# A change to a kernel

A Trainium2 kernel in Tile. Each change is traced through the code before it is run; then its result is given, and at the end why.

## The reference

~~~python
import numpy as np
import jax
import jax.numpy as jnp
def _softmax(x, axis=-1):
    return jax.nn.softmax(x, axis=axis)
def _gelu(x):
    return jax.nn.gelu(x, approximate=True)
def _silu(x):
    return jax.nn.silu(x)
def _sigmoid(x):
    return jax.nn.sigmoid(x)
def _layernorm(x, axis=-1, eps=1e-05):
    m = jnp.mean(x, axis=axis, keepdims=True)
    v = jnp.var(x, axis=axis, keepdims=True)
    return (x - m) / jnp.sqrt(v + eps)
def _scatter_add(tgt, idx, src, axis=0):
    return tgt.at[idx].add(src)
def _segment_sum(src, seg, n):
    return jax.ops.segment_sum(src, seg, n)
kernel_name = 'mk_gnn_preln_d2_gnn_r16_5e939a'
def setup_inputs(seed: int=0):
    np.random.seed(seed)
    _w = jnp.asarray
    def _rec_inputs():
        import jax
        import jax.numpy as jnp
        _gk = jax.random.key(seed)
        x = -0.0003713 + 1 * jax.random.normal(jax.random.fold_in(_gk, 1), (6250, 256), jnp.float32)
        _s = jax.random.randint(jax.random.fold_in(_gk, 2), (50000,), 0, 6250, jnp.int32)
        _d = jax.random.randint(jax.random.fold_in(_gk, 3), (50000,), 0, 6250, jnp.int32)
        _loop = jnp.arange(6250, dtype=jnp.int32)
        src = jnp.concatenate([_s, _d, _loop])
        dst = jnp.concatenate([_d, _s, _loop])
        _o = jnp.argsort(dst, stable=True)
        src = src[_o]
        dst = dst[_o]
        edge_type_8 = jax.random.randint(jax.random.fold_in(_gk, 13), (106250,), 0, 8, jnp.int32)
        return (x, src, dst, edge_type_8)
    x, src, dst, edge_type_8 = _rec_inputs()
    def _L0_gnn_setup():
        import jax, jax.numpy as jnp
        import numpy as np
        N, E, D, R, L = (3125, 15625, 256, 8, 3)
        key = jax.random.key(seed)
        k = jax.random.split(key, 7)
        scale = 1.0 / np.sqrt(D)
        x = jax.random.normal(k[0], (N, D), dtype=jnp.float32)
        edge_index = jax.random.randint(k[1], (2, E), 0, N, dtype=jnp.int64)
        edge_type = jax.random.randint(k[2], (E,), 0, R, dtype=jnp.int64)
        W_rel = jax.random.normal(k[3], (L, R, D, D), dtype=jnp.float32) * scale
        W_root = jax.random.normal(k[4], (L, D, D), dtype=jnp.float32) * scale
        bias = jax.random.normal(k[5], (L, D), dtype=jnp.float32) * 0.02
        return {'x': x, 'edge_index': edge_index, 'edge_type': edge_type, 'W_rel': W_rel, 'W_root': W_root, 'bias': bias}
    _L0_gnn_all = _L0_gnn_setup()
    _L0_gnn_in = {k: v for k, v in _L0_gnn_all.items() if k in ('W_rel', 'W_root', 'bias')}
    del _L0_gnn_all
    def _L1_gnn_setup():
        import jax, jax.numpy as jnp
        import numpy as np
        N_NODES = 6250
        N_EDGES = 200000
        IN_F = 256
        OUT_F = 256
        NEG_SLOPE = 0.2
        key = jax.random.key(seed)
        ks = jax.random.split(key, 8)
        x = jax.random.normal(ks[0], (N_NODES, IN_F), dtype=jnp.float32)
        Wv = jax.random.normal(ks[1], (IN_F, OUT_F), dtype=jnp.float32) / np.sqrt(IN_F)
        bv = jnp.zeros((OUT_F,), dtype=jnp.float32)
        wq = jax.random.normal(ks[2], (OUT_F,), dtype=jnp.float32) / np.sqrt(OUT_F)
        bq = jnp.zeros((), dtype=jnp.float32)
        wk = jax.random.normal(ks[3], (OUT_F,), dtype=jnp.float32) / np.sqrt(OUT_F)
        bk = jnp.zeros((), dtype=jnp.float32)
        src = jax.random.randint(ks[4], (N_EDGES,), 0, N_NODES, dtype=jnp.int32)
        dst = jax.random.randint(ks[5], (N_EDGES,), 0, N_NODES, dtype=jnp.int32)
        return {'x': x, 'Wv': Wv, 'bv': bv, 'wq': wq, 'bq': bq, 'wk': wk, 'bk': bk, 'src': src, 'dst': dst}
    _L1_gnn_all = _L1_gnn_setup()
    _L1_gnn_in = {k: v for k, v in _L1_gnn_all.items() if k in ('Wv', 'bv', 'wq', 'bq', 'wk', 'bk')}
    del _L1_gnn_all
    return {'x': x, 'src': src, 'dst': dst, 'edge_type_8': edge_type_8, 'L0_gnn_W_rel': _L0_gnn_in['W_rel'], 'L0_gnn_W_root': _L0_gnn_in['W_root'], 'L0_gnn_bias': _L0_gnn_in['bias'], 'L1_gnn_Wv': _L1_gnn_in['Wv'], 'L1_gnn_bv': _L1_gnn_in['bv'], 'L1_gnn_wq': _L1_gnn_in['wq'], 'L1_gnn_bq': _L1_gnn_in['bq'], 'L1_gnn_wk': _L1_gnn_in['wk'], 'L1_gnn_bk': _L1_gnn_in['bk']}
def reference(x, src, dst, edge_type_8, L0_gnn_W_rel, L0_gnn_W_root, L0_gnn_bias, L1_gnn_Wv, L1_gnn_bv, L1_gnn_wq, L1_gnn_bq, L1_gnn_wk, L1_gnn_bk):
    import jax
    import jax.numpy as jnp
    def _L0_gnn_ref(x, edge_index, edge_type, W_rel, W_root, bias):
        import jax, jax.numpy as jnp
        import numpy as np
        N, E, D, R, L = (3125, 15625, 256, 8, 3)
        src, dst = (edge_index[0], edge_index[1])
        n_layers = W_rel.shape[0]
        for l in range(n_layers):
            xr = jnp.einsum('nd,rde->rne', x, W_rel[l])
            msg = xr[edge_type, src]
            agg = jax.ops.segment_sum(msg, dst, num_segments=x.shape[0])
            x = jax.nn.relu(agg + x @ W_root[l] + bias[l])
        return x
    def _L1_gnn_ref(x, Wv, bv, wq, bq, wk, bk, src, dst):
        import jax, jax.numpy as jnp
        import numpy as np
        N_NODES = 6250
        N_EDGES = 200000
        IN_F = 256
        OUT_F = 256
        NEG_SLOPE = 0.2
        n = x.shape[0]
        h = x @ Wv + bv
        q = h @ wq + bq
        k = h @ wk + bk
        e = q[src] + k[dst]
        c = jnp.where(e > 0, e, NEG_SLOPE * e)
        m = jax.ops.segment_max(c, dst, num_segments=n)
        ex = jnp.exp(c - m[dst])
        s = jax.ops.segment_sum(ex, dst, num_segments=n)
        attn = ex / s[dst]
        msg = h[src] * attn[:, None]
        out = jax.ops.segment_sum(msg, dst, num_segments=n)
        return out
    edge_index = jnp.stack([src, dst])
    h = jnp.maximum(_layernorm(x, axis=-1), 0.0)
    x = x + _L0_gnn_ref(h, edge_index, edge_type_8, L0_gnn_W_rel, L0_gnn_W_root, L0_gnn_bias)
    h = jnp.maximum(_layernorm(x, axis=-1), 0.0)
    x = x + _L1_gnn_ref(h, L1_gnn_Wv, L1_gnn_bv, L1_gnn_wq, L1_gnn_bq, L1_gnn_wk, L1_gnn_bk, src, dst)
    return x
_drawn_inputs = setup_inputs
def setup_inputs(seed=0):
    import zlib
    import numpy as np
    out = dict(_drawn_inputs(seed))
    spreads = {'L1_gnn_bv': (0.0, 0.8)}
    factors = {'L0_gnn_bias': 8.0, 'L1_gnn_Wv': 4.965, 'L1_gnn_wq': 8.0, 'L1_gnn_wk': 8.0}
    for name, (base, spread) in spreads.items():
        noise = np.random.default_rng([zlib.crc32(name.encode()), seed]).standard_normal(out[name].shape)
        drawn = base * np.exp(spread * noise) if base else spread * noise
        out[name] = jnp.asarray(drawn.astype(out[name].dtype))
    for name, factor in factors.items():
        out[name] = (out[name] * factor).astype(out[name].dtype)
    return out
~~~

## The kernel

This version passes the check below. Parts that the changes do not touch are left out, as marked.

~~~python
import math
from contextlib import ExitStack
import concourse.bass as bass
import concourse.tile as tile
from concourse import mybir
from concourse.bass import ds
from concourse.masks import make_identity
from concourse._compat import with_exitstack
F32 = mybir.dt.float32
BF16 = mybir.dt.bfloat16
I32 = mybir.dt.int32
AF = mybir.ActivationFunctionType
ALU = mybir.AluOpType
AX = mybir.AxisListType
PSUM = bass.MemoryType.PSUM
DRAM = bass.MemoryType.DRAM
P = 128
KS = 19
NO_NODE = 1 << 20
MASKED = -1.0e30
FLOOR = -1.0e29
# ... lines 22 to 27 stand in the diff
def node_ranges(n: int, mean: float) -> list[tuple[int, int]]:
    wander = math.sqrt(mean - 1.0) / mean**1.5
    out = []
    for k in range(n):
# ... lines 32 to 38 stand in the diff
    tc: tile.TileContext,
    x: bass.AP,
    src: bass.AP,
    dst: bass.AP,
    edge_type: bass.AP,
# ... lines 44 to 53 left out
):
    nc = tc.nc
    N, D = x.shape
    E = src.shape[0]
    L, R = w_rel.shape[0], w_rel.shape[1]
    KH = D // P
    NT = -(-N // P)
    BP = -(-E // (P * KS))
    EP = BP * KS
    NB = P * BP
    HX = D + 1
# ... lines 65 to 67 left out
    consts = ctx.enter_context(tc.tile_pool(name="consts", bufs=1))
    dram = ctx.enter_context(tc.tile_pool(name="dram", bufs=1, space=DRAM))
    accp = ctx.enter_context(tc.tile_pool(name="accp", bufs=1))
    ident = consts.tile([P, P], F32)
# ... lines 72 to 75 left out
    eps = consts.tile([P, 1], F32)
# ... lines 77 to 79 left out
    hx = dram.tile([N, HX], F32)
# ... lines 81 to 84 left out
    with tc.tile_pool(name="prep", bufs=1) as prep, \
            tc.tile_pool(name="prep_ps", bufs=1, space=PSUM) as prep_ps:
# ... lines 87 to 118 left out
        ends = prep.tile([P, NT], F32)
        up = prep.tile([P, BP], F32)
        down = prep.tile([P, BP], F32)
        for t_, base, step, n, mult in ((begins, 0, P, NT, 0), (ends, P, P, NT, 0),
                                        (up, 1, 1, BP, BP), (down, NB, -1, BP, -BP)):
# ... lines 124 to 128 left out
        has = prep.tile(shape, F32)
# ... lines 130 to 154 left out
    def windows(body):
        nc.vector.tensor_copy(first, first0)
        with tc.For_i(0, span, P):
            with tc.tile_pool(name="ewp", bufs=4) as ewp:
# ... lines 159 to 167 left out
    def gather(to: bass.AP, table: bass.AP, index: bass.AP):
        nc.gpsimd.indirect_dma_start(
            out=to, out_offset=None, in_=table,
            in_offset=bass.IndirectOffsetOnAxis(ap=index, axis=0))
# ... lines 172 to 174 left out
        xt = pool.tile([P, 4, D], F32, name="xt")
# ... lines 176 to 185 left out
        mv = pool.tile([P, 4, 2], F32, name="mv")
        for i in range(n):
            st = pool.tile([P, 6], F32, name="st")
            nc.vector.bn_stats(st, xt[:, i, :])
            nc.vector.bn_aggr(mv[:, i, :], st)
        rstd = pool.tile([P, 4], F32, name="rstd")
# ... lines 192 to 199 left out
        pt = ps_pool.tile([P, KH, P], F32, name="pt", bufs=2)
# ... lines 201 to 205 left out
    with tc.tile_pool(name="weights", bufs=2) as wp:
        def load_weights(l: int):
            wr = wp.tile([P, KH, R, D], F32, name="wr")
# ... lines 209 to 211 left out
            wo = wp.tile([P, KH, D], F32, name="wo")
            nc.sync.dma_start(wo, w_root[l].rearrange("(k p) e -> p k e", p=P))
            bb = wp.tile([P, D], F32, name="bb")
# ... lines 215 to 230 left out
            po = ps_pool.tile([P, D], F32, name="po", bufs=2)
# ... lines 232 to 234 left out
        weights = load_weights(0)
# ... lines 236 to 242 left out
        for l in range(L):
# ... lines 244 to 260 left out
            if l + 1 < L:
                with tc.tile_pool(name="tw", bufs=3) as tw, \
                        tc.tile_pool(name="tps", bufs=2, space=PSUM) as tps:
                    for t in range(NT):
                        transform(tw, tps, t, relu_t(tw, tps, acc[:, t, :]), weights)
    att = ctx.enter_context(tc.tile_pool(name="att", bufs=1))
    wv_s = att.tile([P, KH, D], F32)
    nc.sync.dma_start(wv_s, wv.rearrange("(k p) e -> p k e", p=P))
    bv_s = att.tile([P, D], F32)
    wq_s = att.tile([P, D], F32)
    wk_s = att.tile([P, D], F32)
    for to, of in ((bv_s, bv), (wq_s, wq), (wk_s, wk)):
        nc.sync.dma_start(to, rows_bcast(of, D))
    bq_s = att.tile([P, 1], F32)
    bk_s = att.tile([P, 1], F32)
    for to, of in ((bq_s, bq), (bk_s, bk)):
        nc.sync.dma_start(to, rows_bcast(of, 1))
    k_n = att.tile([P, NT], F32)
# ... lines 279 to 284 left out
    with tc.tile_pool(name="hw", bufs=3) as hw, \
            tc.tile_pool(name="hps", bufs=2, space=PSUM) as hps:
# ... lines 287 to 298 left out
                row = hw.tile([P, HX], F32, name="row")
                nc.vector.tensor_add(row[:, :D], ps, bv_s)
                scr = hw.tile([P, D], F32, name="scr")
                qk = hw.tile([P, 2], F32, name="qk")
# ... lines 303 to 308 left out
    with tc.tile_pool(name="aw", bufs=2) as aw, \
            tc.tile_pool(name="aps", bufs=2, space=PSUM) as aps:
        chunks = [list(range(g, min(g + 4, KS))) for g in range(0, KS, 4)]
        def attend(t: int, ew, local):
# ... lines 313 to 315 left out
            qm = aw.tile(by_edge, F32, name="qm")
# ... lines 317 to 323 left out
                pq = aps.tile([P, 4, P], F32, name="pq", bufs=3)
# ... lines 325 to 332 left out
            sm = aw.tile([P, 5], F32, name="sm")
# ... lines 334 to 342 left out
            po = aps.tile([P, D], F32, name="po")
            for js in chunks:
# ... lines 345 to 347 left out
                ex = aw.tile([P, 4, P], F32, name="ex", bufs=3)
# ... lines 349 to 389 left out
):
    nc = tc.nc
    N, D = x.shape
    E = src.shape[0]
    L, R = w_rel.shape[0], w_rel.shape[1]
    KH = D // P
    HX = D + 1
# ... lines 397 to 409 stand in the diff
    def rows(t: int) -> int:
        return min(P, N - t * P)
    keep = ctx.enter_context(tc.tile_pool(name="keep", bufs=1))
    dram = ctx.enter_context(tc.tile_pool(name="tables", bufs=1, space=DRAM))
    ident = keep.tile([P, P], F32)
    make_identity(nc, ident)
    eps = keep.tile([P, 1], F32)
    nc.vector.memset(eps, EPS)
    tab = [dram.tile([N + P, 3 * D], BF16, name=f"tab{i}") for i in range(L)]
    hx = dram.tile([N + P, HX], F32, name="hx")
    xa = dram.tile([N + P, D], F32, name="xa")
    src_t = keep.tile([P, NB * P], I32)
    seg = keep.tile([P, NC], F32)
    seg_p = keep.tile([P, NW], F32)
    loc = keep.tile([P, NC], F32)
    loc_p = keep.tile([P, NW], F32)
    base = keep.tile([1, NW], F32)
    base_i = keep.tile([1, NW], I32)
    last_i = keep.tile([P, 1], I32)
# ... lines 429 to 436 stand in the diff
            s = prep.tile([P, NB, P], I32, name=name)
            nb = NC // P
            full = (E - shift) // P - nb * P
            rest = (E - shift) - (nb * P + full) * P
            nc.gpsimd.memset(s[:, nb, :], fill)
            at = a.offset + shift
# ... lines 443 to 449 left out
        dst_r = load_edges("dst_r", dst, NO_NODE, 0, nc.sync)
        typ_r = load_edges("typ_r", edge_type, 0, 0, nc.scalar)
        nxt_r = load_edges("nxt_r", dst, NO_NODE, 1, nc.sync)
        src_r = load_edges("src_r", src, 0, 0, nc.scalar)
        seg_f = prep.tile([P, NB * P], F32)
        nc.vector.scalar_tensor_tensor(seg_f, dst_r, float(R), typ_r, op0=ALU.mult, op1=ALU.add)
# ... lines 456 to 459 left out
        def turned(name: str, a: bass.AP, to: bass.AP | None = None):
            if to is None:
                to = prep.tile([P, NB * P], F32, name=name)
            for g in range(0, NB, 4):
                n = min(4, NB - g)
                pt = prep_ps.tile([P, 4, P], F32, name="turn", bufs=3)
                for i in range(n):
                    nc.tensor.transpose(pt[:, i, :], a[:, (g + i) * P:(g + i + 1) * P], ident)
                nc.vector.tensor_copy(to[:, g * P:(g + n) * P],
                                      pt[:, :n, :].rearrange("p b e -> p (b e)"))
            return to
        dst_t = turned("dst_t", dst_f)
        seg_t = turned("seg_t", seg_f)
        turned("src_t", src_f, src_t)
        front = prep.tile([1, NW], F32)
# ... lines 475 to 484 stand in the diff
        b_ps = prep_ps.tile([P, NW], F32)
        nc.tensor.matmul(b_ps, ones, base, start=True, stop=True)
        base_b = prep.tile([P, NW], F32)
        nc.vector.tensor_copy(base_b, b_ps)
        seg_b = prep.tile([P, NW], F32)
# ... lines 490 to 496 stand in the diff
                nc.gpsimd.memset(lows[n][:, k:k + 1], float(R * lo))
                nc.gpsimd.memset(wides[n][:, k:k + 1], float(R * (hi - lo)))
        over = prep.tile([P, NC], F32)
        for (at, l_v, n), (_, d_v, _), (_, sg_v, _), (_, st_v, _), (_, o_v, _) in zip(
                by_window(loc), by_window(dst_t), by_window(seg), by_window(seg_t),
                by_window(over)):
            shape = [P, at.stop - at.start, n]
            nc.vector.tensor_tensor(l_v, d_v, base_b[:, at].unsqueeze(2).to_broadcast(shape),
                                    ALU.subtract)
            nc.vector.tensor_tensor(sg_v, st_v, seg_b[:, at].unsqueeze(2).to_broadcast(shape),
                                    ALU.subtract)
            nc.vector.tensor_tensor(sg_v, sg_v, lows[n].unsqueeze(1).to_broadcast(shape),
                                    ALU.subtract)
            nc.vector.tensor_tensor(o_v, sg_v, wides[n].unsqueeze(1).to_broadcast(shape),
# ... lines 511 to 523 stand in the diff
        nc.vector.tensor_scalar(scr[:, :full], seg[:, :full], -1.0, -0.5,
                                op0=ALU.mult, op1=ALU.add)
        nc.vector.tensor_reduce(viol[:, 1:2], scr[:, :full], AX.X, ALU.max)
        if rest:
            nc.vector.tensor_copy(viol[:rest, 2:3], over[:rest, full:full + 1])
            nc.vector.tensor_scalar(viol[:rest, 3:4], seg[:rest, full:full + 1], -1.0, -0.5,
                                    op0=ALU.mult, op1=ALU.add)
# ... lines 531 to 536 stand in the diff
        nc.vector.tensor_scalar_add(viol[0:1, 5:6], viol[0:1, 5:6], 0.5)
        nc.vector.tensor_sub(row[:, :NW - 1], base[:, 1:], base[:, :NW - 1])
        nc.vector.tensor_reduce(viol[0:1, 6:7], row[:, :NW - 1], AX.X, ALU.max)
        nc.vector.tensor_scalar_add(viol[0:1, 6:7], viol[0:1, 6:7], -(P + 0.5))
# ... lines 541 to 547 stand in the diff
        bad = prep.tile([P, 1], F32)
        nc.vector.tensor_reduce(bad, viol, AX.X, ALU.max)
        bad_ps = prep_ps.tile([P, P], F32)
        nc.tensor.transpose(bad_ps, bad.to_broadcast([P, P]), ident)
        bad_m = prep.tile([1, 1], F32)
        nc.vector.tensor_reduce(bad_m, bad_ps[0:1, :], AX.X, ALU.max)
# ... lines 554 to 559 left out
        nc.vector.tensor_add(lane, lane, base_b[:, NW - 1:NW])
        nc.vector.tensor_copy(last_i, lane)
        nc.vector.tensor_scalar_min(lane, lane, float(N - 1))
        nc.vector.tensor_copy(last_c, lane)
    def split(hml: bass.AP, v: bass.AP, work: bass.AP, first: str):
        nc.scalar.activation(hml[:, 0, :], v, AF.Relu if first == "relu" else AF.Copy)
# ... lines 566 to 580 stand in the diff
        nc.gpsimd.memset(zero, 0.0)
        nc.scalar.dma_start(tab[0][N:N + P, :], zero)
        for ts in groups:
            n = len(ts)
            xt = nw.tile([P, 4, D], F32, name="xt")
# ... lines 586 to 594 left out
            mv, rstd = statistics(nw, xt, n)
# ... lines 596 to 600 left out
            hml = nw.tile([P, 4, 3, D], BF16, name="hml")
# ... lines 602 to 613 left out
    def ordered_path():
        cst = path.enter_context(tc.tile_pool(name="cst", bufs=1))
        cps = path.enter_context(tc.tile_pool(name="cps", bufs=1, space=PSUM))
        up_s = cst.tile([P, WMAX], F32)
        nc.gpsimd.iota(up_s, pattern=[[1, WMAX]], base=0, channel_multiplier=0,
                       allow_small_or_imprecise_dtypes=True)
# ... lines 620 to 625 stand in the diff
                out=to, out_offset=None, in_=table[:N, :],
                in_offset=bass.IndirectOffsetOnAxis(ap=index, axis=0))
        def at_base(t: int, after: bass.AP):
            first = bs.tile([1, 1], I32, name="first")
            nc.vector.scalar_tensor_tensor(first, after[0:1, 0:1], 0.0, base[:, t:t + 1],
                                           op0=ALU.mult, op1=ALU.add)
            return nc.sync.value_load(first[0:1, 0:1], min_val=0,
                                      max_val=N - P if t < NW - 1 else N - 1)
        with ExitStack() as s:
            s.enter_context(tc.manual_schedule())
            wp = s.enter_context(tc.tile_pool(name="weights", bufs=2))
            mp = s.enter_context(tc.tile_pool(name="msgs", bufs=36))
            op = s.enter_context(tc.tile_pool(name="hots", bufs=10))
            ap_ = s.enter_context(tc.tile_pool(name="aggs", bufs=2))
            rp = s.enter_context(tc.tile_pool(name="rows", bufs=2))
            one = s.enter_context(tc.tile_pool(name="ones", bufs=1))
            gps = s.enter_context(tc.tile_pool(name="gps", bufs=5, space=PSUM))
# ... lines 643 to 654 stand in the diff
                wr = wp.tile([P, KH, R, D], F32, name="wr")
                for k in range(KH):
                    nc.scalar.dma_start(
                        wr[:, k], w_rel[l, :, k * P:(k + 1) * P, :].rearrange("r p e -> p r e"))
                wo = wp.tile([P, KH, D], F32, name="wo")
                nc.scalar.dma_start(wo, w_root[l].rearrange("(k p) e -> p k e", p=P))
                bb = wp.tile([P, D], F32, name="bb")
                nc.scalar.dma_start(bb, rows_bcast(bias[l], D))
# ... lines 663 to 678 stand in the diff
                        nc.tensor.matmul(pt[:, k, :], xt[:, i, k * P:(k + 1) * P], ident_b,
                                         start=(k == 0 and i == 0), stop=(k == KH - 1 and i == 2),
                                         skip_group_check=True)
                x_t = rp.tile([P, KH, P], F32, name="x_t")
# ... lines 683 to 689 stand in the diff
                for i in range(parts):
# ... lines 691 to 746 stand in the diff
            for l in range(L):
                nxt = load_weights(l + 1) if l + 1 < L else load_head()
                hots: list[tuple[bass.AP, bass.AP | None]] = []
                def make_hot(i: int):
                    t, k = order[i]
# ... lines 752 to 756 left out
                    lo, hi = ranges[sizes[t]][k]
                    hot = op.tile([P, WMAX], BF16, name="hot")
                    nc.vector.tensor_scalar(hot[:, :R * (hi - lo)], up[:, :R * (hi - lo)],
                                            seg[:, i:i + 1], None, op0=ALU.is_equal)
                    hots.append((hot, hot_p))
                for i in range(AHEAD):
# ... lines 763 to 769 stand in the diff
                    halves = [b for b in range(2) if R * lo < (b + 1) * SEG // 2
                              and R * hi > b * SEG // 2]
                    if k == 0:
                        banks = [None, None]
                        begun = [False, False]
                        ag = ap_.tile([P, KH, R, P], F32, name="ag")
                    for b in halves:
                        if banks[b] is None:
                            banks[b] = [gps.tile([P, SEG // 2], F32, name="bank")
                                        for _ in range(KH)]
                    def add(msg, hot, lo: int, hi: int):
# ... lines 781 to 783 left out
                        for h in range(KH):
                            for s_ in range(3):
                                w = msg[:, s_, h * P:(h + 1) * P]
                                for a, z, b in cuts:
                                    nc.tensor.matmul(
# ... lines 789 to 791 left out
                                        skip_group_check=True)
# ... lines 793 to 795 left out
                    gather(msg.rearrange("p s d -> p (s d)"), tab[l], src_t[:, i:i + 1])
                    if i + AHEAD < len(order):
                        make_hot(i + AHEAD)
                    hot, hot_p = hots[i]
                    if hot_p is not None:
# ... lines 801 to 820 stand in the diff
                weights = nxt
        with ExitStack() as s:
            mp = s.enter_context(tc.tile_pool(name="heads", bufs=48))
            ep = s.enter_context(tc.tile_pool(name="edges", bufs=6))
            cp = s.enter_context(tc.tile_pool(name="logits", bufs=2))
            rp = s.enter_context(tc.tile_pool(name="rows2", bufs=2))
            aps = s.enter_context(tc.tile_pool(name="aps", bufs=1, space=PSUM))
# ... lines 828 to 834 stand in the diff
                    msg = mp.tile([P, HX], F32, name="head")
                    gather(msg, hx, src_t[:, c:c + 1])
                    refs.append((msg, loc[:, c:c + 1]))
# ... lines 838 to 845 stand in the diff
                for g, js in enumerate(chunks):
# ... lines 847 to 898 stand in the diff
            ordered_path()
    with cmp.Else():
        with ExitStack() as path:
            general_path(path, tc, x, src, dst, edge_type, w_rel, w_root, bias, wv, bv, wq, bq,
                         wk, bk, out)
_INS = ["x", "src", "dst", "edge_type_8", "L0_gnn_W_rel", "L0_gnn_W_root", "L0_gnn_bias",
        "L1_gnn_Wv", "L1_gnn_bv", "L1_gnn_wq", "L1_gnn_bq", "L1_gnn_wk", "L1_gnn_bk"]
def kernel(**inputs):
# ... lines 907 to 913 left out
    for name in _INS:
# ... lines 915 to 918 left out
        args.append(nc.dram_tensor(f"in_{name}_dram", a.shape, _mybir.dt.from_np(a.dtype),
# ... lines 920 to 926 left out
~~~

## The check

Each version is built for the chip and then run in the instruction-level simulator with its race detector on. The run must end, and the outputs must be finite and agree with the reference within bounds. A version can fail by a data race, a semaphore race, a deadlock, NaN or inf, wrong values, a read of memory that it has not written, or a refusal by the build. The simulator fills memory that was never written with NaN and refuses most reads of bytes that still belong to an earlier tile. Tile gives a tile its slot at its first write; tiles of one tag take their slots in the order in which the code first writes them, while other ready work may be reordered; a deadlock over slots is found when the kernel is built. The race detector takes semaphore waits and drains, with what follows from them, as order. Queue order serves between TensorE's matmuls and transposes, except in the row-tile case below; on another engine it does not order a compute instruction's write after an earlier compute instruction's read, whatever the distance. It also counts as data races, when nothing orders them, two engines on one PSUM bank and 32-partition quadrant, reads included; two matmuls from different row tiles of one tiling mode into one bank and quadrant; and two Pool instructions in which different Q7 cores both read or both write the same 16 partitions, the cores being counted from each operand's start partition. A wait on an engine's compute instruction covers its earlier compute instructions. Most reads of SBUF or PSUM bytes last written under another tensor's name are refused, padding included.

## Change 1, to the kernel above

~~~diff
--- before.py
+++ after.py
@@ -22,6 +22,7 @@
 EPS = 1e-5
 SLOPE = 0.2
 CW = 15
+LAST = 5
 SPREAD = 4.5
 def rows_bcast(src: bass.AP, n: int) -> bass.AP:
     return bass.AP(tensor=src.tensor, offset=src.offset, ap=[[0, P], [1, n]])
@@ -32,7 +33,8 @@
         a, b = P * k, P * (k + 1) - 1
         lo = math.floor(a / mean - SPREAD * wander * math.sqrt(a) - 1)
         hi = math.ceil(b / mean + SPREAD * wander * math.sqrt(b) + 2)
-        out.append((max(lo, 0) if k else 0, min(hi, P) if k < n - 1 else P))
+        out.append((max(lo, 0) if k else 0, min(hi, P)))
+    out[-1] = (out[-1][0], P if out[-1][1] > P // 2 else P // 2)
     return out
 def general_path(
     ctx: ExitStack,
@@ -397,13 +399,14 @@
     NT = -(-N // P)
     NC = -(-E // P)
     NB = -(-NC // P)
-    NW = -(-NC // CW)
-    NLONG = NC - NW * (CW - 1)
-    NS = NW - NLONG
-    CL = NLONG * CW
-    sizes = [CW] * NLONG + [CW - 1] * NS
+    NW = -(-(NC - LAST) // CW) + 1
+    NLONG = NC - LAST - (NW - 1) * (CW - 1)
+    NS = NW - 1 - NLONG
+    runs = [(0, NLONG, 0, CW), (NLONG, NS, NLONG * CW, CW - 1), (NW - 1, 1, NC - LAST, LAST)]
+    sizes = [k for _, n, _, k in runs for _ in range(n)]
     first_c = [sum(sizes[:t]) for t in range(NW)]
-    ranges = {n: node_ranges(n, E / N) for n in (CW, CW - 1)}
+    ranges = {k: node_ranges(k, E / N) for k in (CW, CW - 1, LAST)}
+    spans = {k: ranges[k][-1][1] for k in ranges}
     SEG = R * P
     WMAX = R * max(b - a for n in ranges for a, b in ranges[n])
     groups = [list(range(g, min(g + 4, NT))) for g in range(0, NT, 4)]
@@ -429,8 +432,12 @@
     last_c = keep.tile([P, 1], I32)
     bad_i = keep.tile([1, 1], I32)
     def by_window(a: bass.AP):
-        return ((slice(0, NLONG), a[:, :CL].rearrange("p (t k) -> p t k", k=CW), CW),
-                (slice(NLONG, NW), a[:, CL:NC].rearrange("p (t k) -> p t k", k=CW - 1), CW - 1))
+        return [(slice(w, w + n), a[:, c:c + n * k].rearrange("p (t k) -> p t k", k=k), k)
+                for w, n, c, k in runs]
+    def in_front(a: bass.AP):
+        for w, n, c, k in runs:
+            i = 0 if w else 1
+            yield (slice(w + i, w + n), a[:, c - 1 + i * k:c + (n - 1) * k:k])
     with tc.tile_pool(name="prep", bufs=1) as prep, \
             tc.tile_pool(name="prep_ps", bufs=1, space=PSUM) as prep_ps:
         def load_edges(name: str, a: bass.AP, fill: int, shift: int, eng):
@@ -475,10 +482,8 @@
         nc.vector.memset(front[:, 0:1], -1.0)
         for at, view, k in by_window(dst_t):
             nc.vector.tensor_copy(base[:, at], view[0:1, :, 0])
-        nc.vector.tensor_copy(front[:, 1:NLONG + 1],
-                              dst_t[0:1, CW - 1:CL:CW])
-        nc.vector.tensor_copy(front[:, NLONG + 1:NW],
-                              dst_t[0:1, CL + CW - 2:NC - (CW - 1):CW - 1])
+        for at, view in in_front(dst_t):
+            nc.vector.tensor_copy(front[:, at], view[0:1, :])
         nc.vector.tensor_copy(base_i, base)
         ones = prep.tile([1, P], F32)
         nc.vector.memset(ones, 1.0)
@@ -490,7 +495,7 @@
         nc.vector.tensor_scalar_mul(seg_b, b_ps, float(R))
         lows = {}
         wides = {}
-        for n in (CW, CW - 1):
+        for n in ranges:
             lows[n] = prep.tile([P, n], F32, name=f"lows{n}")
             wides[n] = prep.tile([P, n], F32, name=f"wides{n}")
             for k, (lo, hi) in enumerate(ranges[n]):
@@ -511,13 +516,11 @@
                                     ALU.subtract)
         for to, of, b in ((loc_p, dst_t, base_b), (seg_p, seg_t, seg_b)):
             nc.vector.memset(to[:, 0:1], -1.0)
-            nc.vector.tensor_tensor(to[:, 1:NLONG + 1], of[:, CW - 1:CL:CW],
-                                    b[:, 1:NLONG + 1], ALU.subtract)
-            nc.vector.tensor_tensor(to[:, NLONG + 1:NW], of[:, CL + CW - 2:NC - (CW - 1):CW - 1],
-                                    b[:, NLONG + 1:NW], ALU.subtract)
+            for at, view in in_front(of):
+                nc.vector.tensor_tensor(to[:, at], view, b[:, at], ALU.subtract)
         full = E // P
         rest = E - full * P
-        viol = prep.tile([P, 8], F32)
+        viol = prep.tile([P, 9], F32)
         nc.vector.memset(viol, -1.0)
         scr = prep.tile([P, NB * P], F32)
         nc.vector.tensor_reduce(viol[:, 0:1], over[:, :full], AX.X, ALU.max)
@@ -531,6 +534,9 @@
         nc.vector.tensor_tensor(scr, dst_r, nxt_r, ALU.subtract)
         nc.vector.tensor_reduce(viol[:, 4:5], scr, AX.X, ALU.max)
         nc.vector.tensor_scalar_add(viol[:, 4:5], viol[:, 4:5], -0.5)
+        nc.vector.scalar_tensor_tensor(scr, nxt_r, float(N), dst_r, op0=ALU.min, op1=ALU.subtract)
+        nc.vector.tensor_reduce(viol[:, 8:9], scr, AX.X, ALU.max)
+        nc.vector.tensor_scalar_add(viol[:, 8:9], viol[:, 8:9], -1.5)
         row = prep.tile([1, NW], F32)
         nc.vector.tensor_sub(row, front, base)
         nc.vector.tensor_reduce(viol[0:1, 5:6], row, AX.X, ALU.max)
@@ -541,7 +547,8 @@
         ends = prep.tile([1, 4], F32)
         nc.vector.tensor_scalar_add(ends[:, 0:1], base[:, 0:1], -0.5)
         nc.vector.tensor_scalar_add(ends[:, 1:2], base[:, NW - 2:NW - 1], float(P - N) - 0.5)
-        nc.vector.tensor_scalar(ends[:, 2:3], base[:, NW - 1:NW], -1.0, float(N - P) - 0.5,
+        nc.vector.tensor_scalar(ends[:, 2:3], base[:, NW - 1:NW], -1.0,
+                                float(N - spans[LAST]) - 0.5,
                                 op0=ALU.mult, op1=ALU.add)
         nc.vector.tensor_scalar_add(ends[:, 3:4], base[:, NW - 1:NW], float(1 - N) - 0.5)
         nc.vector.tensor_reduce(viol[0:1, 7:8], ends, AX.X, ALU.max)
@@ -566,15 +573,15 @@
         nc.vector.scalar_tensor_tensor(work, v, 0.0, hml[:, 0, :], op0=ALU.max, op1=ALU.subtract)
         nc.scalar.copy(hml[:, 1, :], work)
         nc.vector.tensor_sub(hml[:, 2, :], work, hml[:, 1, :])
-    def statistics(pool, xt: bass.AP, n: int):
+    def statistics(pool, xt: bass.AP, n: int, m: int = P):
         mv = pool.tile([P, 4, 2], F32, name="mv")
         for i in range(n):
             st = pool.tile([P, 6], F32, name="st")
-            nc.vector.bn_stats(st, xt[:, i, :])
-            nc.vector.bn_aggr(mv[:, i, :], st)
+            nc.vector.bn_stats(st[:m], xt[:m, i, :])
+            nc.vector.bn_aggr(mv[:m, i, :], st[:m])
         rstd = pool.tile([P, 4], F32, name="rstd")
-        nc.scalar.activation(rstd[:, :n], mv[:, :n, 1], AF.Sqrt, bias=eps)
-        nc.vector.reciprocal(rstd[:, :n], rstd[:, :n])
+        nc.scalar.activation(rstd[:m, :n], mv[:m, :n, 1], AF.Sqrt, bias=eps[:m])
+        nc.vector.reciprocal(rstd[:m, :n], rstd[:m, :n])
         return mv, rstd
     with tc.tile_pool(name="nw", bufs=3) as nw:
         zero = nw.tile([P, 3 * D], BF16, bufs=1)
@@ -620,6 +627,8 @@
         up = cps.tile([P, WMAX], F32)
         nc.vector.tensor_copy(up, up_s)
         k_n = cst.tile([P, NW], F32)
+        wv_s = cst.tile([P, KH, D], F32)
+        bv_s = cst.tile([P, D], F32)
         bs = path.enter_context(tc.tile_pool(name="bs", bufs=3))
         def gather(to: bass.AP, table: bass.AP, index: bass.AP):
             nc.gpsimd.indirect_dma_start(
@@ -643,12 +652,14 @@
             ops = s.enter_context(tc.tile_pool(name="ops", bufs=1, space=PSUM))
             AHEAD = 5
             STEPS = CW - 1
-            wv_s = one.tile([P, KH, D], F32)
-            bv_s = one.tile([P, D], F32)
-            wq_s = one.tile([P, D], F32)
-            wk_s = one.tile([P, D], F32)
-            bq_s = one.tile([P, 1], F32)
-            bk_s = one.tile([P, 1], F32)
+            heads = []
+            for name in ("q", "k"):
+                heads.append([one.tile([P, D], F32, name=f"w{name}"),
+                              one.tile([P, 1], F32, name=f"b{name}"),
+                              one.tile([P, D], F32, name=f"u{name}"),
+                              one.tile([P, 1], F32, name=f"c{name}")])
+            ones_p = one.tile([P, P], F32)
+            nc.vector.memset(ones_p, 1.0)
             ident_b = one.tile([P, P], BF16)
             nc.vector.tensor_copy(ident_b, ident)
             def load_weights(l: int):
@@ -663,16 +674,39 @@
                 return wr, wo, bb
             def load_head():
                 nc.scalar.dma_start(wv_s, wv.rearrange("(k p) e -> p k e", p=P))
-                for to, of in ((bv_s, bv), (wq_s, wq), (wk_s, wk)):
-                    nc.scalar.dma_start(to, rows_bcast(of, D))
-                for to, of in ((bq_s, bq), (bk_s, bk)):
-                    nc.scalar.dma_start(to, rows_bcast(of, 1))
-            def evacuate(banks, half: int, ag: bass.AP):
+                nc.scalar.dma_start(bv_s, rows_bcast(bv, D))
+                for (w, b, _, _), w_of, b_of in zip(heads, (wq, wk), (bq, bk)):
+                    nc.scalar.dma_start(w, rows_bcast(w_of, D))
+                    nc.scalar.dma_start(b, rows_bcast(b_of, 1))
+            def turn_heads():
+                for w, b, u, c in heads:
+                    scr = rp.tile([P, D], F32, name="scr")
+                    col = rp.tile([P, KH], F32, name="col")
+                    diag = rp.tile([P, KH, P], F32, name="x_t")
+                    pt = ops.tile([P, KH, P], F32, name="pt")
+                    for h in range(KH):
+                        nc.vector.scalar_tensor_tensor(
+                            scr, wv_s[:, h, :], 1.0, w, op0=ALU.mult, op1=ALU.mult,
+                            accum_out=col[:, h:h + 1])
+                        nc.vector.tensor_scalar(diag[:, h, :], ident, col[:, h:h + 1], None,
+                                                op0=ALU.mult)
+                        nc.tensor.matmul(pt[:, h, :], ones_p, diag[:, h, :], start=(h == 0),
+                                         stop=(h == KH - 1), skip_group_check=True)
+                    nc.scalar.copy(u, pt.rearrange("p h f -> p (h f)"))
+                    nc.vector.scalar_tensor_tensor(scr, bv_s, 1.0, w, op0=ALU.mult, op1=ALU.mult,
+                                                   accum_out=c)
+                    nc.vector.tensor_add(c, c, b)
+            def evacuate(banks, half: int, ag: bass.AP, both: bool):
                 for h in range(KH):
-                    nc.scalar.copy(ag[:, h, :, half * (P // 2):(half + 1) * (P // 2)],
-                                   banks[half][h].rearrange("p (n r) -> p r n", r=R))
-            def finish(l: int, at, xt: bass.AP, ag: bass.AP, weights, t: int):
+                    to = ag[:, h, :, half * (P // 2):(half + 1) * (P // 2)]
+                    of = banks[half][h].rearrange("p (n r) -> p r n", r=R)
+                    if h and both:
+                        nc.vector.tensor_copy(to, of)
+                    else:
+                        nc.scalar.copy(to, of)
+            def finish(l: int, at, xt: bass.AP, x0, ag: bass.AP, weights, t: int):
                 wr, wo, bb = weights
+                m = spans[sizes[t]]
                 pt = ops.tile([P, KH, P], F32, name="pt")
                 for k in range(KH):
                     for i in range(3):
@@ -683,7 +717,7 @@
                 nc.scalar.copy(x_t, pt)
                 yield
                 last = l + 1 == L
-                parts = STEPS - (6 if last else 2)
+                parts = STEPS - (4 if last else 2)
                 todo = [(r, h) for r in range(R) for h in range(KH)] + [(R, h) for h in range(KH)]
                 po = ops.tile([P, D], F32, name="po")
                 done = 0
@@ -691,56 +725,44 @@
                     upto = len(todo) * (i + 1) // parts
                     for r, h in todo[done:upto]:
                         if r < R:
-                            nc.tensor.matmul(po, ag[:, h, r, :], wr[:, h, r, :],
+                            nc.tensor.matmul(po[:m], ag[:, h, r, :m], wr[:, h, r, :],
                                              start=(r == 0 and h == 0), stop=False,
                                              skip_group_check=True)
                         else:
-                            nc.tensor.matmul(po, x_t[:, h, :], wo[:, h, :], start=False,
+                            nc.tensor.matmul(po[:m], x_t[:, h, :m], wo[:, h, :], start=False,
                                              stop=(h == KH - 1), skip_group_check=True)
                     done = upto
                     yield
-                nc.vector.tensor_add(po, po, bb)
+                nc.vector.tensor_add(po[:m], po[:m], bb[:m])
                 if not last:
                     hml = rp.tile([P, 3, D], BF16, name="hml")
-                    split(hml, po, po, "relu")
-                    nc.sync.dma_start(tab[l + 1][ds(at, P), :], hml.rearrange("p s d -> p (s d)"))
+                    split(hml[:m], po[:m], po[:m], "relu")
+                    nc.sync.dma_start(tab[l + 1][ds(at, m), :],
+                                      hml[:m].rearrange("p s d -> p (s d)"))
                     yield
                     return
-                x0 = rp.tile([P, D], F32, name="x0")
-                if t < NW - 1:
-                    nc.sync.dma_start(x0, x[ds(at, P), :])
-                else:
-                    gather(x0, x, last_c)
                 x1 = rp.tile([P, 1, D], F32, name="x1")
-                nc.vector.scalar_tensor_tensor(x1[:, 0, :], po, 0.0, x0, op0=ALU.max, op1=ALU.add)
-                nc.sync.dma_start(xa[ds(at, P), :], x1[:, 0, :])
+                nc.vector.scalar_tensor_tensor(x1[:m, 0, :], po[:m], 0.0, x0[:m], op0=ALU.max,
+                                               op1=ALU.add)
                 yield
-                mv, rstd = statistics(rp, x1, 1)
-                nc.vector.tensor_scalar(x1[:, 0, :], x1[:, 0, :], mv[:, 0, 0:1], rstd[:, 0:1],
-                                        op0=ALU.subtract, op1=ALU.mult)
+                mv, rstd = statistics(rp, x1, 1, m)
+                shift = rp.tile([P, 1], F32, name="shift")
+                nc.vector.scalar_tensor_tensor(shift[:m], mv[:m, 0, 0:1], -1.0, rstd[:m, 0:1],
+                                               op0=ALU.mult, op1=ALU.mult)
+                row = rp.tile([P, HX], F32, name="row")
+                nc.scalar.activation(row[:m, :D], x1[:m, 0, :], AF.Relu, bias=shift[:m],
+                                     scale=rstd[:m, 0:1])
+                nc.sync.dma_start(xa[ds(at, m), :], x1[:m, 0, :])
                 yield
-                pt = ops.tile([P, KH, P], F32, name="pt")
-                for k in range(KH):
-                    nc.tensor.transpose(pt[:, k, :], x1[:, 0, k * P:(k + 1) * P], ident)
-                h_t = rp.tile([P, KH, P], F32, name="h_t")
-                nc.scalar.activation(h_t, pt, AF.Relu)
-                yield
-                ph = ops.tile([P, D], F32, name="po")
-                for h in range(KH):
-                    nc.tensor.matmul(ph, h_t[:, h, :], wv_s[:, h, :], start=(h == 0),
-                                     stop=(h == KH - 1))
-                yield
-                nc.vector.tensor_add(ph, ph, bv_s)
-                row = rp.tile([P, HX], F32, name="row")
-                nc.scalar.copy(row[:, :D], ph)
                 scr = rp.tile([P, D], F32, name="scr")
                 qk = rp.tile([P, 2], F32, name="qk")
-                for c, w in ((0, wq_s), (1, wk_s)):
-                    nc.vector.scalar_tensor_tensor(scr, ph, 1.0, w, op0=ALU.mult, op1=ALU.mult,
-                                                   accum_out=qk[:, c:c + 1])
-                nc.vector.tensor_add(row[:, D:HX], qk[:, 0:1], bq_s)
-                nc.vector.tensor_add(k_n[:, t:t + 1], qk[:, 1:2], bk_s)
-                nc.sync.dma_start(hx[ds(at, P), :], row)
+                for c, (_, _, u, off) in enumerate(heads):
+                    nc.vector.scalar_tensor_tensor(scr[:m], row[:m, :D], 1.0, u[:m], op0=ALU.mult,
+                                                   op1=ALU.mult, accum_out=qk[:m, c:c + 1])
+                    to = k_n[:m, t:t + 1] if c else row[:m, D:HX]
+                    nc.vector.tensor_add(to, qk[:m, c:c + 1], off[:m])
+                    if c == 0:
+                        nc.sync.dma_start(hx[ds(at, m), :], row[:m])
                 yield
             order = [(t, k) for t in range(NW) for k in range(sizes[t])]
             weights = load_weights(0)
@@ -763,7 +785,7 @@
                     make_hot(i)
                 ahead = None
                 unfinished = []
-                banks = begun = ag = at = xt = None
+                banks = begun = ag = at = xt = x0 = None
                 for i, (t, k) in enumerate(order):
                     n = sizes[t]
                     lo, hi = ranges[n][k]
@@ -801,20 +823,29 @@
                         add(ahead, hot_p, 0, R)
                     add(msg, hot, R * lo, R * hi)
                     ahead = msg
+                    final = t == NW - 1
                     if 0 in halves and (k == n - 1 or R * ranges[n][k + 1][0] >= SEG // 2):
-                        evacuate(banks, 0, ag)
-                    if k == n - 1:
-                        evacuate(banks, 1, ag)
-                    if unfinished:
-                        if next(unfinished[0], "done") == "done":
+                        evacuate(banks, 0, ag, final)
+                    if k == n - 1 and banks[1] is not None:
+                        evacuate(banks, 1, ag, final)
+                    for _ in range(-(-STEPS // (n - 1)) if final else 1):
+                        while unfinished and next(unfinished[0], "done") == "done":
                             unfinished.pop(0)
-                    if k == 4:
+                    if l == L - 1 and i == CW // 2:
+                        turn_heads()
+                    if k == 1:
                         at = nc.sync.value_load(base_i[0:1, t:t + 1], min_val=0,
                                                 max_val=N - P if t < NW - 1 else N - 1)
                         xt = rp.tile([P, 3, D], BF16, name="xt")
                         nc.sync.dma_start(xt.rearrange("p s d -> p (s d)"), tab[l][ds(at, P), :])
+                        if l == L - 1:
+                            x0 = rp.tile([P, D], F32, name="x0")
+                            if final:
+                                gather(x0, x, last_c)
+                            else:
+                                nc.sync.dma_start(x0, x[ds(at, P), :])
                     if k == n - 1:
-                        unfinished.append(finish(l, at, xt, ag, weights, t))
+                        unfinished.append(finish(l, at, xt, x0, ag, weights, t))
                 for f in unfinished:
                     for _ in f:
                         pass
@@ -828,7 +859,7 @@
             NE = CW + 1
             ahead = None
             for t in range(NW):
-                n = sizes[t]
+                n, m = sizes[t], spans[sizes[t]]
                 refs = [] if ahead is None else [(ahead, loc_p[:, t:t + 1])]
                 for k in range(n):
                     c = first_c[t] + k
@@ -838,8 +869,8 @@
                 ahead = refs[-1][0]
                 chunks = [list(range(g, min(g + 4, len(refs)))) for g in range(0, len(refs), 4)]
                 sm = rp.tile([P, 8], F32, name="sm")
-                k2 = sm[:, 0:1]
-                k1 = k_n[:, t:t + 1]
+                k2 = sm[:m, 0:1]
+                k1 = k_n[:m, t:t + 1]
                 nc.vector.tensor_scalar_mul(k2, k1, SLOPE)
                 c_t = cp.tile([P, NE * P], F32, name="c")
                 tops = rp.tile([P, 4], F32, name="tops")
@@ -847,52 +878,64 @@
                     pq = aps.tile([P, 4, P], F32, name="pq", bufs=3)
                     for i, j in enumerate(js):
                         other = ep.tile([P, P], F32, name="other")
-                        nc.vector.tensor_scalar(other, up[:, :P], refs[j][1], None,
+                        nc.vector.tensor_scalar(other[:, :m], up[:, :m], refs[j][1], None,
                                                 op0=ALU.not_equal)
                         if j == 0:
                             at = at_base(t, other)
                             xt = rp.tile([P, D], F32, name="xt")
-                            nc.sync.dma_start(xt, xa[ds(at, P), :])
+                            nc.sync.dma_start(xt[:m], xa[ds(at, m), :])
+                            nc.vector.tensor_add(xt[:m], xt[:m], bv_s[:m])
                         qm = ep.tile([P, P], F32, name="qm")
-                        nc.scalar.activation(qm, other, AF.Identity, scale=MASKED,
+                        nc.scalar.activation(qm[:, :m], other[:, :m], AF.Identity, scale=MASKED,
                                              bias=refs[j][0][:, D:HX])
-                        nc.tensor.transpose(pq[:, i, :], qm, ident)
-                    flat = pq[:, :len(js), :].rearrange("p j e -> p (j e)")
-                    to = c_t[:, js[0] * P:(js[-1] + 1) * P]
+                        nc.tensor.transpose(pq[:m, i, :], qm[:, :m], ident)
+                    flat = pq[:m, :len(js), :].rearrange("p j e -> p (j e)")
+                    to = c_t[:m, js[0] * P:(js[-1] + 1) * P]
                     nc.scalar.activation(to, flat, AF.Identity, scale=SLOPE, bias=k2)
-                    nc.vector.tensor_reduce(tops[:, g:g + 1], flat, AX.X, ALU.max)
+                    nc.vector.tensor_reduce(tops[:m, g:g + 1], flat, AX.X, ALU.max)
                     nc.vector.scalar_tensor_tensor(to, flat, k1, to, op0=ALU.add, op1=ALU.max)
                 ng = len(chunks)
-                top, m2, neg, tot, inv = (sm[:, i:i + 1] for i in range(1, 6))
-                nc.vector.tensor_reduce(top, tops[:, :ng], AX.X, ALU.max)
+                top, m2, neg, tot, inv = (sm[:m, i:i + 1] for i in range(1, 6))
+                nc.vector.tensor_reduce(top, tops[:m, :ng], AX.X, ALU.max)
                 nc.vector.tensor_scalar(m2, top, SLOPE, k2, op0=ALU.mult, op1=ALU.add)
                 nc.vector.scalar_tensor_tensor(neg, top, k1, m2, op0=ALU.add, op1=ALU.max)
                 nc.vector.tensor_scalar(neg, neg, FLOOR, -1.0, op0=ALU.max, op1=ALU.mult)
                 w_ = len(refs) * P
-                nc.scalar.activation(c_t[:, :w_], c_t[:, :w_], AF.Exp, bias=neg, accum_out=tot)
-                po = aps.tile([P, D], F32, name="po")
+                nc.scalar.activation(c_t[:m, :w_], c_t[:m, :w_], AF.Exp, bias=neg, accum_out=tot)
+                pf = aps.tile([P, KH, P], F32, name="pf")
                 for g, js in enumerate(chunks):
-                    pe = aps.tile([P, 4, P], F32, name="pe", bufs=3)
+                    pe = aps.tile([P, 4, P], F32, name="pe", bufs=2)
                     for i, j in enumerate(js):
-                        nc.tensor.transpose(pe[:, i, :], c_t[:, j * P:(j + 1) * P], ident)
+                        nc.tensor.transpose(pe[:, i, :m], c_t[:m, j * P:(j + 1) * P],
+                                            ident[:m, :m])
                     ex = ep.tile([P, 4, P], F32, name="ex", bufs=3)
                     if g % 2:
-                        nc.scalar.copy(ex[:, :len(js), :], pe[:, :len(js), :])
+                        nc.scalar.copy(ex[:, :len(js), :m], pe[:, :len(js), :m])
                     else:
-                        nc.vector.tensor_copy(ex[:, :len(js), :], pe[:, :len(js), :])
+                        nc.vector.tensor_copy(ex[:, :len(js), :m], pe[:, :len(js), :m])
                     for i, j in enumerate(js):
-                        nc.tensor.matmul(po, ex[:, i, :], refs[j][0][:, :D],
-                                         start=(j == 0), stop=(j == len(refs) - 1))
+                        for h in range(KH):
+                            nc.tensor.matmul(
+                                pf[:, h, :m], refs[j][0][:, h * P:(h + 1) * P], ex[:, i, :m],
+                                start=(j == 0 and h == 0),
+                                stop=(j == len(refs) - 1 and h == KH - 1), skip_group_check=True)
+                fs = rp.tile([P, KH, P], F32, name="fs")
+                nc.scalar.copy(fs[:, :, :m], pf[:, :, :m])
+                po = aps.tile([P, D], F32, name="po")
+                for h in range(KH):
+                    nc.tensor.matmul(po[:m], fs[:, h, :m], wv_s[:, h, :], start=(h == 0),
+                                     stop=(h == KH - 1))
                 nc.vector.tensor_scalar_max(inv, tot, 1e-30)
                 nc.vector.reciprocal(inv, inv)
                 y = rp.tile([P, D], F32, name="y")
-                nc.vector.scalar_tensor_tensor(y, po, inv, xt, op0=ALU.mult, op1=ALU.add)
+                nc.vector.scalar_tensor_tensor(y[:m], po[:m], inv, xt[:m], op0=ALU.mult,
+                                               op1=ALU.add)
                 if t < NW - 1:
-                    nc.sync.dma_start(out[ds(at, P), :], y)
+                    nc.sync.dma_start(out[ds(at, m), :], y[:m])
                 else:
                     nc.gpsimd.indirect_dma_start(
-                        out=out, out_offset=bass.IndirectOffsetOnAxis(ap=last_i, axis=0),
-                        in_=y, in_offset=None, bounds_check=N - 1, oob_is_err=False)
+                        out=out, out_offset=bass.IndirectOffsetOnAxis(ap=last_i[:m], axis=0),
+                        in_=y[:m], in_offset=None, bounds_check=N - 1, oob_is_err=False)
     unordered = nc.values_load(bad_i, min_val=0, max_val=1)
     with tc.If(unordered == 0) as cmp:
         with ExitStack() as path:
~~~

### Trace

1. Hunks in order.
- `LAST = 5`; `node_ranges` caps the last `hi` at 64 or 128.
- `NW`, `NLONG`, `NS`, `runs`, `spans`: a third, short window.
- `by_window`, `in_front`; `front`, `lows`, `wides`, `loc_p`, `seg_p` follow them.
- `viol` gets column 8; `ends[:, 2:3]` uses `spans[LAST]`.
- `statistics` takes `m`.
- `wv_s`, `bv_s` move to `cst`; `heads`, `ones_p` are new.
- `turn_heads`: tags `scr`, `col`, `x_t`, PSUM `pt`.
- `evacuate`: bank h=1 goes to VectorE when `both`.
- `finish`: `[:m]` slices; `hx` holds relu(layernorm) and q; `x0` is a parameter.
- Main loop: pacing of generators, `xt` and `x0` loaded at k == 1.
- Attention: `[:m]` slices, PSUM `pf`, `pe` bufs 2, `fs`, `wv_s` applied last.

2. Numbers. E=106250, NC=831, mean 17. NW=ceil(826/15)+1=57, NLONG=826−56·14=42, NS=14. Columns: 630+196+5=831. For LAST, k=4: b=639, wander=4/70.1=0.0571, hi=ceil(37.6+6.5+2)=47, so `spans[5]`=64. For k=13 of 14: b=1791, hi=ceil(105.4+10.9+2)=119, so 128; size 15 gives 128 too. Only t=56 has m=64.

3. `in_front`. Run 0 (i=1): windows 1..41, columns 14:615:15, 41 values. Run 1: windows 42..55, columns 629:812:14, 14 values ending at 811. Run 2: window 56, columns 825:826, one value. Each is the column before the window's first; shapes agree.

4. Do the `viol` tests keep the ordered path? Column 8 is min(nxt, N) − dst − 1.5. Self-loops make steps of at most 1; the last edge gives 6250−6249=1, and fill lanes go negative. Base of window 56 is dst at edge 826·128=105728, with 522 edges left, about 31 nodes, so about 6219. It satisfies 6186 ≤ base ≤ 6249. Base of window 55 is about 6114 with a spread near 3, under the limit 6122. The choice of path does not decide correctness as long as the unchanged `general_path` is right, and that code is largely left out.

5. Last window, aggregation. `R * hi` ≤ 512 = SEG/2, so `halves` is [0] throughout and `banks[1]` stays None; `banks[1] is not None` skips it. For k<4 the next lo is below 64, so half 0 is evacuated once, at k=4. The range at k=4 runs to 64, so bank columns up to 511 are written. `ag[..., :64]` is written and `ag[:, h, r, :m]` reads exactly that. ScalarE reads bank h=0 and VectorE bank h=1, separate tiles in separate banks, so no collision arises.

6. Pacing. Non-last `finish`: 1+12+1=14 yields, parts=12; last: 1+10+3=14. In window 1, k=0..13 take the 14 yields and k=14 pops. With size 14, the generator is popped at k=0 of the following window, and the `while` advances the next one in the same trip. In the final window ceil(14/4)=4 steps per trip finish window 55's generator at k=3.

7. Slots in `rp` (bufs 2) for `xt` and `x0` written at k == 1. `xt(t)` needs `xt(t−2)` released; that was read in step one of `finish(t−2)`, at window t−1, k=0. `x0(t)` needs `x0(t−2)` released, read at yield 12 of `finish(t−2)`, window t−1, k=11. Both reads precede the write in code order, so no cycle forms. `po` (bufs 1) of `finish(t−1)` is written at k=1 (in the final window already at k=0), after `po(t−2)` was last read.

8. `turn_heads` at i=7, l=2. `unfinished` is empty: the previous layer was drained and window 0 appends at i=14. `pt` is therefore free. `wv_s`, `bv_s`, `w`, `b` come from `load_head()`, called at the top of that layer. col[p,h]=Σ_e Wv[128h+p,e]·w[e]; ones·diag gives pt[m,h,f]=col[f,h], so u=Wv·w on every row. The Trainium skill, "PSUM — Partial Sum Buffer", states that a first matmul clears the bits of the whole bank, and later ones overwrite where the bit is clear; h=1 thus overwrites columns 128..255. c=bv·w+b. Then q=r·u+c equals (r·Wv+bv)·wq+bq.

9. `finish` tail. `Relu(rstd·x1 − mean·rstd)` is the reference's h. `x1` is no longer overwritten, so the later `xa` store carries x+L0. `row[:m, D:HX]` is written at c=0 before the `hx` store; `k_n[:m, t]` at c=1, read as `[:m]`. Pointer operands start at partition 0 in SBUF.

10. DRAM coverage. In the last window `tab[l+1]`, `hx`, `xa` get rows at..at+63, reaching at least 6249 because base ≥ 6186. Gathers read `table[:N]`, all written. The `xt` load still reads `ds(at, P)`, rows up to about 6346. Window 55 writes up to about 6241 and window 56 up to about 6282. For `tab[0]`, rows N..N+127 are zeroed by `nc.scalar.dma_start(tab[0][N:N + P, :], zero)`. For `tab[1]` and `tab[2]` no printed line writes rows 6283..6346. Before the change the store `ds(at, P)` covered exactly the rows loaded; now `ds(at, m)` covers half. At l=1, t=56, `xt` partitions 64..127 receive unwritten DRAM, NaN-filled.

11. Where that goes. The matmul `pt[:, k, :], xt[:, i, k*P:(k+1)*P], ident_b` takes all 128 partitions of `xt` as the contraction. pt[f,n]=Σ_p xt[p,f]·ident[p,n]. For n<64 the terms p≥64 are NaN·0, which is NaN. Every column of `pt` becomes NaN, including `x_t[:, h, :m]`; the slice does not shield it. `po[:m]` becomes NaN. `split` applies Relu and max; the Trainium skill does not say what those give for NaN. If NaN is kept, `tab[2]` rows 6219.. spread it; if it is suppressed, those rows are wrong. Lines 77–84 and 586–613 are left out; the printed zeroing names `tab[0]` alone, with `zero` written to no other table in view.

12. Attention, briefly. PSUM: `up` 1 bank (WMAX·4 under 2 KiB), `pq` 3, `pe` 2, `pf` 1, `po` 1: 8 of 8. `pf` starts once at j=0, h=0; h=1 overwrites on clear bits, later j accumulate. Output is inv·(Σ ex·r)·Wv + x1 + bv, correct since weights sum to 1 for nodes with edges. `ident[:m, :m]` matches a 64-partition input. `xa` is read as `ds(at, m)`, as written. The add on `xt` follows its DMA under tile dependencies.

13. Weighing. Build, slots and algebra close. The one fault is certain on every schedule: the 128-row load from `tab[1]` at l=1, t=56 covers 64 rows no store writes. The tile is the same DRAM tensor with no earlier owner, so the DMA most likely copies the NaN fill, and the identity matmul spreads it over the window. A refusal at the load itself is the alternative; NaN on the way is the forecast.

Verdict before the run: it produces NaN or inf (chance of passing: 6 in 100).

### Result

The version produced NaN or inf.

~~~text
NonfiniteError: tab1_68 has 49152 nan elements, 50%
~~~

## Trying a fix

Step 10 found it: `tab1_68` is `tab[1]`, and 49152 = 64 · 768 elements are half of the 128-row `xt` load at l=1, t=56. The load must take only the stored rows, and the identity contraction only the loaded partitions; the other tail transfers already use `m`.

~~~diff
--- before.py
+++ after.py
@@ -711,5 +711,5 @@
                 for k in range(KH):
                     for i in range(3):
-                        nc.tensor.matmul(pt[:, k, :], xt[:, i, k * P:(k + 1) * P], ident_b,
+                        nc.tensor.matmul(pt[:, k, :], xt[:m, i, k * P:(k + 1) * P], ident_b[:m],
                                          start=(k == 0 and i == 0), stop=(k == KH - 1 and i == 2),
                                          skip_group_check=True)
@@ -838,5 +838,6 @@
                                                 max_val=N - P if t < NW - 1 else N - 1)
                         xt = rp.tile([P, 3, D], BF16, name="xt")
-                        nc.sync.dma_start(xt.rearrange("p s d -> p (s d)"), tab[l][ds(at, P), :])
+                        nc.sync.dma_start(xt[:spans[n]].rearrange("p s d -> p (s d)"),
+                                          tab[l][ds(at, spans[n]), :])
                         if l == L - 1:
                             x0 = rp.tile([P, D], F32, name="x0")
~~~

At t=56 the load takes 64 stored rows and the contraction runs over those 64 partitions. `ident_b[:m]` still has 128 columns, so `pt` is wholly written, with zeros from column 64, and `nc.scalar.copy(x_t, pt)` reads nothing unwritten. Both operands start at partition 0, and no tile or slot is added. The risk is in what the stop hid: layer l=2, `turn_heads` and the reordered attention have not yet been shown to run. Chance of passing: 82 in 100.

The patched version passed the check.

The run confirms that the mismatch between store and load was the fault and that nothing behind it fails in the simulator; the patched version was not run on a chip. It cures the fault and adds no order. It gives up nothing of the change. Neither hunk was tested alone. "the other tail transfers already use `m`" is false of `gather(x0, x, last_c)`, which fills 128 partitions from the input `x`, harmlessly.

## Why change 1 failed

The deciding rule is the simulator's NaN fill of unwritten memory, applied to the row counts of one table. Before the change the store and the load in `ordered_path` both took `P` rows from the same base, so each load found its rows written.

On a chip (not run) those rows hold stale DRAM that meets zeros of `ident_b` for the columns used: harmless if finite, likely NaN if the bytes decode as NaN or inf.

The trace in hindsight. Step 10 decided it, from the row ranges of store and load at l=1, t=56. The last sentence of step 4 is false: the faulty load stands in `ordered_path`, so the choice of path does decide the outcome, and the table's name in the message shows that the ordered path was taken. The result settles step 11's doubt about left-out lines: nothing there fills those rows of `tab[1]`. Of step 13's two outcomes the check reported NaN, but it named the table, so the stop likely came at the load, and the spread through the identity matmul, Relu and max was likely never reached. Step 4's bases (about 6219, 6114) were estimates; step 12's size for `up` was asserted without computing `WMAX`. The patched version's pass bears out the slots, pacing and algebra of steps 5 to 9 and 12 in the simulator.

To carry over. When a change narrows a store to a scratch DRAM table to `m` rows, list every load of that table and compare row ranges for the short window. Slicing a matmul's output does not exclude rows that still enter its contraction.
